# A change to a kernel

A Trainium2 kernel in raw Bass. Each change is traced through the code before it is run; then its result is given, and at the end why.

## The inputs

From the reference program:

~~~python
kernel_name = 'mk_macaron_d1_jaxref_r8_6ba0c9'
~~~

The reference program's inputs, by name, type and shape:

~~~text
L0_attn_x: float32 [8, 512, 128]
L0_attn_w_qkv: float32 [384, 128]
L0_attn_w_out: float32 [128, 128]
L0_ffn_cn_w1: float32 [128, 128]
L0_ffn_cn_b1: float32 [128]
L0_ffn_cn_w2: float32 [128, 64]
L0_ffn_cn_b2: float32 [64]
L0_ffn_cn_w3: float32 [64, 32]
L0_ffn_cn_b3: float32 [32]
L0_ffn_cn_w4: float32 [32, 1]
L0_ffn_cn_b4: float32 [1]
L0_ffn_gc_w1: float32 [128, 64]
L0_ffn_gc_b1: float32 [64]
L0_ffn_gc_w2: float32 [64, 32]
L0_ffn_gc_b2: float32 [32]
L0_ffn_gc_w3: float32 [32, 1]
L0_ffn_gc_b3: float32 [1]
L0_ffn_adaptive_range: float32 [1]
~~~

## The kernel

This version passes the check below. Parts that the changes do not touch are left out, as marked.

~~~python
from contextlib import ExitStack
import concourse.bass as bass
from concourse import mybir
P = 128
F32 = mybir.dt.float32
BF16 = mybir.dt.bfloat16
ALU = mybir.AluOpType
ACT = mybir.ActivationFunctionType
AX_X = mybir.AxisListType.X
EPS = 1e-5
BASE_COUPLING = 0.1
GF_SHARE, TF_SHARE = 0.7, 0.3
CYCLES = 3
# ... lines 14 to 16 left out
def macaron_kernel(nc, x, w_qkv, w_out, cn, gc, adaptive_range, cos_t, sin_t, ident_t, out):
    B, S, D = x.shape
    H, DH = 16, D // 16
    T = S // P
    HP = H // 2
    HALF = H // 2
    PAIRS = HALF // 2
    G = B // 4
    HEAD_ROWS = TERMS * DH
    MAX_ROW = 2 * HEAD_ROWS
    ROWS = MAX_ROW + 6
    SCALE = float(DH) ** -0.5
    VC = 32
    (w1, b1, w2, b2, w3, b3, w4, b4), (g1, gb1, g2, gb2, g3, gb3) = cn, gc
    with ExitStack() as ctx:
        def sb(name, shape, dt=F32):
            return ctx.enter_context(nc.sbuf_tensor(name, shape, dt))
        def sem(name):
            return ctx.enter_context(nc.semaphore(name))
        ps = ctx.enter_context(nc.psum_tensor("ps", [P, 8, 512], F32))
        xs = sb("xs", [P, B, T, D])
        st = sb("st", [P, B, T, D])
# ... lines 39 to 55 left out
        big = sb("big", [P, 8, T * S])
        by_group = big[:].rearrange("p (g j) (b s) -> p g j b s", g=G, b=4)
        xT, h1 = by_group[:, :, 0], by_group[:, :, 1]
        tmp = big[:].rearrange("p (g j) (b t d) -> p g j b t d", g=G, b=4, t=T)[:, :, 2]
        h2, h3 = by_group[:, :, 3, 0:2], by_group[:, :, 3, 2]
        wnat = big[:, 7, 3 * S:3 * S + 4 * D].rearrange("p (a d) -> p a d", a=4)
        probs = big
        xn = st[:, 0:2]
# ... lines 64 to 69 stand in the diff
        rc, rd = sb("rc", [P, S]), sb("rd", [P, S])
        parts = sb("parts", [P, 2, 3, S], BF16)
        qst = sb("qst", [ROWS, 2, HP, S], BF16)
        kst = sb("kst", [ROWS, 2, HP, 2, S], BF16)
        orow = sb("orow", [3, S], BF16)
        vst = sb("vst", [P, 2, T, H, VC])
        nmax = sb("nmax", [P, 2, T, 2, PAIRS])
        nres = sb("nres", [P, T, 2, PAIRS])
        nparts = sb("nparts", [P, T, 2, 3, PAIRS], BF16)
        mrow = sb("mrow", [6 * PAIRS, S], BF16)
        rden = sb("rden", [P, T, H])
        S_ = {}
        for name in (
            "ident_in half_ready ln_var x_in0 x_in1 x_in2 x_in3 w_in w1_in cst_in wc_in st_out setup_dve setup_pool ones_dma ident_ready halves "
            "wT_ready wT_copied ln_stats ln_mv ln_rstd ln_out x_new first_q "
            "xn_ready xT_ready xnT_done q_ready q_done k_ready k_done v_ready v_done swapped rope_a rope_b "
            "rope_c part1 res1 part2 parts_ready fill0 fill1 st_ready st_used s_ready s_used "
            "exp_done pv_ready pv_used pv_step n1 nr1 n2 n3 maxT_ready maxT_done mrow_out0 mrow_out1 "
            "oT_ready oT_rden oT_used on_done onT_ready onT_done proj_ready proj_done kept0 kept1"
        ).split():
            S_[name] = sem(name)
        for g in range(G):
            for name in "T_ready T_copied L1_ready h1_done L2_ready h2_done L3_ready h3_done L4_ready th_done cs0 cs1 cs_ready mul_done upd_dve mul_pool upd_pool gh1_ready gh1_done gh2_ready gh2_done gth_ready gth_done s0_ready half_added".split():
                S_[name, g] = sem(f"{name}_{g}")
        def s(name, g=None):
            return S_[name] if g is None else S_[name, g]
        x_dram = x.rearrange("b (t p) d -> p b t d", p=P)
        out_dram = out.rearrange("b (t p) d -> p b t d", p=P)
        col = lambda v: v.rearrange("(p a) -> p a", a=1)
        def waits_for(eng, semaphore, count):
            if not isinstance(count, int) or count > 0:
                eng.wait_ge(semaphore, count)
        block = ctx.enter_context(nc.Block())
# ... lines 103 to 108 stand in the diff
            for i in (-1, 0, 1):
                iteration(i, i % 2, i, i)
            with eng.Fori(1, B // 2 - 1) as j:
# ... lines 112 to 117 stand in the diff
            return ps[:, (g + step) % 2, 0:4]
        def coupling(g, k, a):
            v = cs[:, g, a:a + 2, k]
            return v.rearrange("p u t -> p t u").unsqueeze(3).to_broadcast([P, k.stop - k.start, 2, 32])
        @block.sync
        def _(sp):
            def load_x(pair):
                sp.dma_start(xs[:, 2 * pair:2 * pair + 2], x_dram[:, 2 * pair:2 * pair + 2])\
                    .then_inc(s(f"x_in{pair}"), 16)
            load_x(0)
            sp.dma_start(ident[:], ident_t).then_inc(s("ident_in"), 16)
            sp.dma_start(w1s[:], w1).then_inc(s("w1_in"), 16)
            sp.dma_start(b1s[:], col(b1)).then_inc(s("w1_in"), 16)
            load_x(1)
            sp.wait_ge(s("setup_dve"), 1)
# ... lines 133 to 141 left out
            for dst, src in jobs:
                sp.dma_start(dst, src).then_inc(s("wc_in"), 16)
            load_x(2)
            load_x(3)
            sp.dma_start(wnat[:, 3], w_out).then_inc(s("w_in"), 16)
            for j in range(2):
                src = w_qkv[j * D:(j + 1) * D].rearrange("(f hp par d) c -> par f d hp c", f=2, par=2, d=DH)
                for par in range(2):
                    for f in range(2):
                        r = 64 * par + 32 * f
                        sp.dma_start(wnat[r:r + 32, j], src[par, f]).then_inc(s("w_in"), 16)
            sp.dma_start(wnat[:, 2], w_qkv[2 * D:3 * D]).then_inc(s("w_in"), 16)
            sp.dma_start(cosb[:], cos_t).then_inc(s("cst_in"), 16)
            sp.dma_start(sinb[:], sin_t).then_inc(s("cst_in"), 16)
            sp.wait_ge(s("setup_pool"), 1)
            for q in range(2):
                for par in range(2):
# ... lines 159 to 165 stand in the diff
                        if (Q_PARTS, K_PARTS)[k][t] == part:
# ... lines 167 to 205 stand in the diff
            sp.wait_ge(s("st_out"), 16 * B)
        @block.gpsimd
        def _(pool):
            nc.gpsimd.memset(minus_half[:], -0.5).then_inc(s("half_ready"), 1)
            def multiply(it, g):
                pool.wait_ge(s("cs_ready", g), it + 1)
                b, k = 4 * g + 3, slice(3 * T, 4 * T)
                for a in range(2):
                    last = nc.gpsimd.tensor_tensor(
# ... lines 215 to 218 left out
            def update(it, g):
                multiply(it, g)
                pool.wait_ge(s("mul_pool", g), it + 1)
                nc.gpsimd.tensor_tensor(st[:, 4 * g + 3], st[:, 4 * g + 3], tmp[:, g, 3], ALU.add)\
# ... lines 223 to 227 left out
            def cycles(n):
                with pool.Fori(0, CYCLES - 1) as c:
                    for g in range(G):
                        update(CYCLES * n + c, g)
            def rope_and_split(b, k):
                n = 2 * b + k - 1
                pool.wait_ge(s("q_done" if k == 0 else "k_done"), b + 1)
                nc.gpsimd.tensor_tensor(ra[:], qkf[:, k], cosb[:], ALU.mult).then_inc(s("rope_a"), 1)
                pool.wait_ge(s("swapped"), n + 2)
                nc.gpsimd.tensor_tensor(rb[:], qksw[:, k], sinb[:], ALU.mult).then_inc(s("rope_b"), 1)
# ... lines 238 to 245 stand in the diff
                nc.gpsimd.tensor_tensor(rd[:], rc[:], parts[:, k, 0], ALU.subtract).then_inc(s("res1"), 1)
                nc.gpsimd.tensor_tensor(parts[:, k, 1], rc[:], parts[:, k, 0], ALU.subtract).then_inc(s("part2"), 1)
                pool.wait_ge(s("res1"), n + 1)
                pool.wait_ge(s("part2"), n + 1)
                nc.gpsimd.tensor_tensor(parts[:, k, 2], rd[:], parts[:, k, 1], ALU.subtract)\
                    .then_inc(s("parts_ready"), 1)
            def iteration(i, q, first, last):
                if first >= 0 and last <= B - 3:
                    invert(LN_CALLS + i + 2, slice(q, q + 1))
                    rope_and_split(i + 2, 0)
                    rope_and_split(i + 2, 1)
            pool.wait_ge(s("half_ready"), 1)
            for pair in range(LN_CALLS):
                invert(pair, slice(2 * pair, 2 * pair + 2))
            nc.gpsimd.memset(orow[:], 1.0)
            nc.gpsimd.memset(kst[:].rearrange("p q h e c -> p (q h e c)").bitcast(F32), 0.0)\
                .then_inc(s("setup_pool"), 1)
            cycles(0)
            multiply(CYCLES - 1, 0)
            invert(LN_CALLS, slice(0, 1))
            pool.wait_ge(s("cst_in"), 32)
            rope_and_split(0, 1)
            invert(LN_CALLS + 1, slice(1, 2))
            multiply(CYCLES - 1, 1)
            rope_and_split(1, 0)
            rope_and_split(1, 1)
            pipeline(pool, iteration)
            for pair in range(LN_CALLS):
                invert(LN_CALLS + B + pair, slice(2 * pair, 2 * pair + 2))
            cycles(1)
            for g in range(G):
                multiply(2 * CYCLES - 1, g)
        @block.vector
        def _(dve):
# ... lines 280 to 283 left out
            nc.vector.memset(vst[:].rearrange("p q t h c -> p (q t h) c")[:, :, DH:DH + 1], 1.0)\
# ... lines 285 to 290 left out
            def token_variance(call, slots):
# ... lines 292 to 296 left out
                nc.vector.tensor_scalar(var[:, slots], mv[:, slots, :, 1], EPS, None, ALU.add)\
                    .then_inc(s("ln_var"), 1)
            def normalise_tokens(src, dst, slot, ready):
                for t in range(T):
                    last = nc.vector.tensor_scalar(dst[:, t], src[:, t], mv[:, slot, t, 0:1], rstd[:, slot, t:t + 1],
                                                   ALU.subtract, ALU.mult)
                last.then_inc(ready, 1)
            def pair_variance(n, pair):
                call, slots = (LN_CALLS + B) * n + pair, slice(2 * pair, 2 * pair + 2)
                if n == 0:
                    dve.wait_ge(s(f"x_in{pair}"), 16)
                token_stats(call, [xs[:, 2 * pair], xs[:, 2 * pair + 1]], slots)
                dve.wait_ge(s("ln_stats"), call + 1)
                token_variance(call, slots)
            def pair_normalise(n, pair):
                dve.wait_ge(s("ln_rstd"), (LN_CALLS + B) * n + pair + 1)
                for b in (2 * pair, 2 * pair + 1):
                    normalise_tokens(xs[:, b], st[:, b], b, s("ln_out"))
# ... lines 315 to 321 left out
            def couple(it, g):
                dve.wait_ge(s("th_done", g), it + 1)
                waits_for(dve, s("mul_pool", g), it)
                nc.vector.scalar_tensor_tensor(
                    cs[:, g, 0].rearrange("p (b t) -> p b t", b=4), th[:, g], ar_tf[:],
                    s0[:, 4 * g:4 * g + 4].unsqueeze(2).to_broadcast([P, 4, T]), ALU.mult, ALU.add)\
# ... lines 328 to 332 left out
            def multiply(g, k):
                for a in range(2):
                    last = nc.vector.tensor_tensor(
# ... lines 336 to 338 left out
                last.then_inc(s("mul_done", g), 1)
            def update(it, g):
# ... lines 341 to 343 left out
                for k in range(3):
                    dve.wait_ge(s("mul_done", g), 3 * it + k + 1)
                    nc.vector.tensor_tensor(st[:, 4 * g + k], st[:, 4 * g + k], tmp[:, g, k], ALU.add)\
                        .then_inc(s("upd_dve", g), 1)
            def add_half(v, b):
                x_b = xs[:, b].rearrange("p t d -> p (t d)")
                return nc.vector.scalar_tensor_tensor(x_b, v.rearrange("p t d -> p (t d)"), 0.5, x_b,
                                                      ALU.mult, ALU.add)
            def add_state(n, g):
                for k in range(4):
                    if k < 3:
                        dve.wait_ge(s("upd_dve", g), 3 * (CYCLES - 1) * (n + 1) - 2 + k)
                    else:
                        dve.wait_ge(s("upd_pool", g), (CYCLES - 1) * (n + 1))
                    add_half(st[:, 4 * g + k], 4 * g + k).then_inc(s("half_added", g), 1)
            def finish(n, g, k):
                if k < 3:
                    dve.wait_ge(s("mul_done", g), 3 * (CYCLES * (n + 1) - 1) + k + 1)
                else:
                    dve.wait_ge(s("mul_pool", g), CYCLES * (n + 1))
                dve.wait_ge(s("half_added", g), 4 * n + k + 1)
                add_half(tmp[:, g, k], 4 * g + k).then_inc(s("x_new"), 1)
            def cycles(n):
                for c in range(CYCLES - 1):
                    for g in range(G):
                        if c == 0:
                            dve.wait_ge(s("gth_done", g), n + 1)
                            nc.vector.tensor_scalar(s0[:, 4 * g:4 * g + 4], gth[:, 4 * g:4 * g + 4], ar_gf[:],
                                                    BASE_COUPLING, ALU.mult, ALU.add).then_inc(s("s0_ready", g), 1)
                            dve.wait_ge(s("s0_ready", g), n + 1)
# ... lines 374 to 382 stand in the diff
            def split_max(b, half):
                n = 2 * b + half
                dve.wait_ge(s("s_used"), 2 * (b * H + (half + 1) * HALF))
                waits_for(dve, s("maxT_ready"), n)
                m = nmax[:, half]
                nc.vector.tensor_copy(nparts[:, :, :, 0], m).then_inc(s("n1"), 1)
                dve.wait_ge(s("n1"), n + 1)
                nc.vector.tensor_tensor(nres[:], m, nparts[:, :, :, 0], ALU.subtract).then_inc(s("nr1"), 1)
                dve.wait_ge(s("nr1"), n + 1)
                nc.vector.tensor_copy(nparts[:, :, :, 1], nres[:]).then_inc(s("n2"), 1)
                dve.wait_ge(s("n2"), n + 1)
                nc.vector.tensor_tensor(nparts[:, :, :, 2], nres[:], nparts[:, :, :, 1], ALU.subtract)\
                    .then_inc(s("n3"), 1)
            def normalise(i, lt):
                n = (i - 1) * T + lt
                dve.wait_ge(s("oT_ready"), n + 1)
                o = ps[:, 7, :].rearrange("p (h c) -> p h c", c=VC)
                nc.vector.reciprocal(rden[:, lt, :], o[:, :, DH]).then_inc(s("oT_rden"), 1)
                dve.wait_ge(s("oT_rden"), n + 1)
                waits_for(dve, s("onT_ready"), i - 1)
                nc.vector.tensor_tensor(on[:, lt].rearrange("p (h d) -> p h d", d=DH), o[:, :, 0:DH],
                                        rden[:, lt].unsqueeze(2).to_broadcast([P, H, DH]), ALU.mult)\
                    .then_inc(s("oT_used"), 1)
            def residual(i):
                dve.wait_ge(s("proj_ready"), i)
                nc.vector.tensor_tensor(batch_of(xs, i - 1), ps[:, 7, :], batch_of(xs, i - 1), ALU.add)\
                    .then_inc(s("proj_done"), 1)
            def batch_of(v, b):
                if isinstance(b, int):
                    return v[:, b].rearrange("p t d -> p (t d)")
                return v[:].rearrange("p b t d -> p (b t d)")[:, bass.ds(b * (T * D), T * D)]
            def swap(b, k):
# ... lines 415 to 430 stand in the diff
                        dve.wait_ge(s("ln_rstd"), LN_CALLS + b + 1)
                        waits_for(dve, s("xT_ready"), b - 1)
# ... lines 433 to 450 stand in the diff
                dve.wait_ge(s("ln_stats"), LN_CALLS + b + 1)
                token_variance(LN_CALLS + b, slice(b, b + 1))
            def first_normalise(b):
                dve.wait_ge(s("ln_rstd"), LN_CALLS + b + 1)
                normalise_tokens(xs[:, b], xn[:, b], b, s("xn_ready"))
            def rope_and_split_first_q():
                fa, fb, fc, fd = (xT[:, 0, j] for j in range(4))
                dve.wait_ge(s("cst_in"), 32)
                dve.wait_ge(s("q_done"), 1)
                swap(0, 0)
                nc.vector.tensor_tensor(fa, qkf[:, 0], cosb[:], ALU.mult).then_inc(s("first_q"), 1)
                dve.wait_ge(s("k_done"), 1)
                swap(0, 1)
                dve.wait_ge(s("swapped"), 1)
# ... lines 465 to 476 stand in the diff
                pair_normalise(0, pair)
            halves()
            for pair in range(LN_CALLS // 2, LN_CALLS):
                pair_variance(0, pair)
            for pair in range(LN_CALLS // 2, LN_CALLS):
                pair_normalise(0, pair)
            nc.vector.tensor_copy(ident_bf[:], ident[:]).then_inc(s("ident_ready"), 1)
            dve.wait_ge(s("halves"), 1)
            cycles(0)
# ... lines 486 to 498 stand in the diff
            couple(CYCLES - 1, 1)
            for k in range(3):
                multiply(1, k)
            for k in range(4):
                finish(0, 1, k)
            for k in range(2):
                dve.wait_ge(s("qk"[k] + "_done"), 2)
# ... lines 506 to 516 stand in the diff
            dve.wait_ge(s("proj_done"), B)
            pair_variance(1, LN_CALLS - 1)
            pair_normalise(1, LN_CALLS - 1)
            cycles(1)
            for g in range(G):
                couple(2 * CYCLES - 1, g)
                for k in range(3):
                    multiply(g, k)
                for k in range(4):
                    finish(1, g, k)
        @block.scalar
        def _(act):
            def evacuate(dst, src):
                return nc.scalar.activation(dst, src, ACT.Copy)
            def turned(it, g, first=False):
                for k in range(4):
                    act.wait_ge(s("T_ready", g), 4 * it + k + 1)
                    nc.scalar.activation(xT[:, g, k], ps[:, 4 * g + k, :], ACT.Copy,
                                         accum_out=gm[:, 4 * g + k:4 * g + k + 1] if first else None)\
                        .then_inc(s("T_copied", g), 1)
            def gelu1(it, g, ks):
                for k in ks:
                    act.wait_ge(s("L1_ready", g), 4 * it + k + 1)
                    nc.scalar.activation(h1[:, g, k], ps[:, 4 * g + k, :], ACT.Gelu, bias=b1s[:])\
                        .then_inc(s("h1_done", g), 1)
            def gelu2(it, g, ks=(0, 1)):
                for k in ks:
                    act.wait_ge(s("L2_ready", g), 2 * it + k + 1)
                    nc.scalar.activation(h2[:, g, k], ps[:, 4 * g + k, :], ACT.Gelu, bias=b2s[:])\
                        .then_inc(s("h2_done", g), 1)
            def gelu3(it, g):
                act.wait_ge(s("L3_ready", g), it + 1)
                nc.scalar.activation(h3[:, g], ps[:, 4 * g + 2, :], ACT.Gelu, bias=b3s[:]).then_inc(s("h3_done", g), 1)
            def tanh(it, g):
                act.wait_ge(s("L4_ready", g), it + 1)
                nc.scalar.activation(th[:, g].rearrange("p b t -> p t b"),
                                     ps[:, 4 * g + 3, 0:4 * T].rearrange("p (t b) -> p t b", b=4),
# ... lines 554 to 566 left out
            def first_cycle(n):
                it = CYCLES * n
# ... lines 569 to 591 left out
            def feed_forward(n):
                first_cycle(n)
                with act.Fori(1, CYCLES) as c:
                    it = CYCLES * n + c
# ... lines 596 to 601 left out
                gelu3(CYCLES * n + CYCLES - 1, 1)
                tanh(CYCLES * n + CYCLES - 1, 1)
            def exps(i, u):
                for mt in range(T):
                    act.wait_ge(s("st_ready"), (i * H + u) * T + mt + 1)
                    if mt == 0 and u % 4 == 0:
                        waits_for(act, s("pv_ready"), 4 * i + u // 4 - 1)
                    nc.scalar.activation(probs[:, u % 8, S * mt:S * (mt + 1)], ps[:, mt % 2, :],
                                         ACT.Exp, scale=SCALE).then_inc(s("exp_done"), 1)
            def take_pv(i, q, u):
# ... lines 612 to 615 left out
                waits_for(act, s("oT_ready"), T * (b - (g == 0)))
                evacuate(output_T(g, (q if b is i else 1 - q)), ps[:, 6, :]).then_inc(s("pv_used"), 1)
            def iteration(i, q, first, last):
                for u in range(H):
                    if first >= 0 and last <= B - 1:
                        exps(i, u)
                    if first >= 0 and last <= B - 3:
                        b = i + 2
                        if u == 2:
                            act.wait_ge(s("xT_ready"), b + 1)
                            evacuate(xnT[:, q], ps[:, 7, :]).then_inc(s("xnT_done"), 1)
                        if u in (3, 4):
                            k = u - 3
                            act.wait_ge(s("qk"[k] + "_ready"), b + 1)
# ... lines 630 to 643 stand in the diff
                            take_pv(i, q, u + 1)
            def take_onT(i):
# ... lines 646 to 656 stand in the diff
            for b in range(2):
                act.wait_ge(s("xT_ready"), b + 1)
                evacuate(xnT[:, b], ps[:, 0, :]).then_inc(s("xnT_done"), 1)
                for k in range(2):
                    act.wait_ge(s("qk"[k] + "_ready"), b + 1)
                    if b == 1 and k == 0:
                        act.wait_ge(s("first_q"), 2)
                    if b == 1 and k == 1:
                        act.wait_ge(s("rope_b"), 1)
                    evacuate(qkf[:, k], ps[:, 1 - k, :]).then_inc(s("qk"[k] + "_done"), 1)
            pipeline(act, iteration)
            iteration(B - 1, 1, B - 1, B - 1)
# ... lines 669 to 671 left out
        def _(pe):
            def turn(it, n, g, k, first):
                if first:
                    pe.wait_ge(s("ln_out"), B * n + 4 * g + k + 1)
                elif k < 3:
# ... lines 677 to 679 left out
                for t in range(T):
                    last = nc.tensor.transpose(ps[:, 4 * g + k, P * t:P * t + P], st[:, 4 * g + k, t], ident[:])
                last.then_inc(s("T_ready", g), 1)
            def layer1(it, g, ks):
                for k in ks:
                    pe.wait_ge(s("T_copied", g), 4 * it + k + 1)
                    nc.tensor.matmul(ps[:, 4 * g + k, :], w1s[:], xT[:, g, k], start=True, stop=True)\
                        .then_inc(s("L1_ready", g), 1)
            def layer2(it, g, pairs=(0, 1)):
                for pr in pairs:
                    pe.wait_ge(s("h1_done", g), 4 * it + 2 * pr + 2)
                    for k in range(2):
                        last = nc.tensor.matmul(ps[64 * k:64 * k + 64, 4 * g + pr, :], w2s[:], h1[:, g, 2 * pr + k],
                                                start=True, stop=True)
                    last.then_inc(s("L2_ready", g), 1)
            def layer3(it, g):
                pe.wait_ge(s("h2_done", g), 2 * it + 2)
                for pr in range(2):
                    last = nc.tensor.matmul(ps[64 * pr:64 * pr + 64, 4 * g + 2, :], w3s[:], h2[:, g, pr],
                                            start=True, stop=True)
                last.then_inc(s("L3_ready", g), 1)
            def layer4(it, g):
                pe.wait_ge(s("h3_done", g), it + 1)
                for t in range(T):
                    last = nc.tensor.matmul(ps[:, 4 * g + 3, 4 * t:4 * t + 4], h3[:, g, P * t:P * t + P], w4s[:],
                                            start=True, stop=True)
                last.then_inc(s("L4_ready", g), 1)
            def global1(n, g):
                pe.wait_ge(s("T_copied", g), 4 * CYCLES * n + 4)
                if g == 0:
                    pe.wait_ge(s("h2_done", 0), 2 * CYCLES * n + 1)
# ... lines 711 to 722 left out
            def first_cycle(n):
                it = CYCLES * n
                def between(u):
                    if n == 1:
                        side_work(B, 0, u, B, B)
                for k in range(4):
                    turn(it, n, 0, k, True)
                if n == 0:
                    pe.wait_ge(s("w1_in"), 32)
                for k in range(4):
                    layer1(it, 0, (k,))
                    between(7 + k)
# ... lines 735 to 743 stand in the diff
                layer4(it, 0)
                pe.wait_ge(s("halves"), 1)
                global3(n, 0)
                for k in range(4):
                    turn(it, n, 1, k, True)
                layer1(it, 1, (0, 1))
# ... lines 750 to 752 left out
                layer2(it, 1)
                global3(n, 1)
            def feed_forward(n):
                first_cycle(n)
                with pe.Fori(1, CYCLES) as c:
                    it = CYCLES * n + c
                    for g in range(G):
# ... lines 760 to 767 left out
                        layer2(it, g)
                layer3(CYCLES * n + CYCLES - 1, 1)
                layer4(CYCLES * n + CYCLES - 1, 1)
            def scores_T(i, q, u, mt):
                n = (i * H + u) * T + mt
                if u % HALF == 0 and mt == 0:
                    pe.wait_ge(s(f"mrow_out{u // HALF}"), 16 * i + 16)
                waits_for(pe, s("exp_done"), n - 1)
# ... lines 776 to 787 stand in the diff
                g = u // 4 - 1
                b, qb = (i, q) if g >= 0 else (i - 1, 1 - q)
                g, mt = g % 4, u % 4
                if mt == 0:
                    pe.wait_ge(s("exp_done"), (4 * b + g + 1) * 4 * T)
                    waits_for(pe, s("pv_used"), 4 * b + g)
                    if g == 0:
                        pe.wait_ge(s("v_done"), b + 1)
                for j in range(4):
                    h = 4 * g + j
                    last = nc.tensor.matmul(ps[32 * j:32 * j + 32, 6, :], vst[:, qb, mt, h, :],
# ... lines 799 to 801 left out
            def project(b, w, ready, xq):
                nc.tensor.matmul(ps[:, 7, :], wT[:, w], xnT[:, xq], start=True, stop=True).then_inc(s(ready), 1)
            def turn_max(b, half):
                pe.wait_ge(s("n3"), 2 * b + half + 1)
                for t in range(T):
                    last = nc.tensor.transpose(ps[0:6 * PAIRS, 7, 0:S // 2].bitcast(BF16)[:, P * t:P * t + P],
                                               nparts[:, t].rearrange("p a k h -> p (a k h)"), ident_bf[:])
                last.then_inc(s("maxT_ready"), 1)
            def side_work(i, q, u, first, last_i):
                a_on = first >= 0 and last_i <= B - 3
                c_on = first >= 1
                if u == 2 and a_on:
                    b = i + 2
                    waits_for(pe, s("proj_done"), i - 1)
                    waits_for(pe, s("maxT_done"), 2 * (i + 1) - 1)
                    waits_for(pe, s("v_done"), i + 1)
                    waits_for(pe, s("k_done"), i + 2)
                    pe.wait_ge(s("xn_ready"), b + 1)
                    for t in range(T):
                        last = nc.tensor.transpose(ps[:, 7, P * t:P * t + P], xn[:, q, t], ident[:])
# ... lines 822 to 828 left out
                if u == 5 and first >= 0 and last_i <= B - 1:
                    waits_for(pe, s("k_done"), i + 3 if a_on else 0)
                    waits_for(pe, s("proj_done"), i - 1 if not a_on else 0)
                    turn_max(i, 1)
                if u == 6 and first >= -1 and last_i <= B - 2:
                    waits_for(pe, s("k_done"), i + 3 if a_on else 0)
                    waits_for(pe, s("maxT_done"), 2 * i + 2 if first >= 0 else 0)
                    for t in range(T):
                        last = nc.tensor.matmul(ps[:, 7, P * t:P * t + P], xnT[:, 1 - q, P * t:P * t + P], wT[:, 2],
                                                start=True, stop=True)
                    last.then_inc(s("v_ready"), 1)
                if c_on and 7 <= u < 7 + T:
                    lt = u - 7
                    if lt == 0:
                        pe.wait_ge(s("pv_used"), 4 * i)
                        waits_for(pe, s("proj_done"), i - 1)
                        waits_for(pe, s("v_done"), i + 2 if last_i <= B - 2 else 0)
                        waits_for(pe, s("maxT_done"), 2 * i + 2 if last_i <= B - 1 else 0)
                    waits_for(pe, s("oT_used"), T * (i - 1) + lt)
# ... lines 848 to 873 stand in the diff
                            scores_T(i, q, u, t)
                        if s_on:
                            scores(i, q, u, t)
                    if pv_on:
                        products(i, q, u)
                    for t in (2, 3):
                        if st_on:
                            scores_T(i, q, u, t)
                        if s_on:
                            scores(i, q, u, t)
                    side_work(i, q, u, first, last)
# ... lines 885 to 887 left out
            for j in range(4):
                last = nc.tensor.transpose(ps[:, 1, P * j:P * j + P], wnat[:, j], ident[:])
            last.then_inc(s("wT_ready"), 1)
            for b in range(2):
                pe.wait_ge(s("xn_ready"), b + 1)
                waits_for(pe, s("k_done"), b)
                for t in range(T):
                    last = nc.tensor.transpose(ps[:, 0, P * t:P * t + P], xn[:, b, t], ident[:])
# ... lines 896 to 899 left out
                waits_for(pe, s("q_done"), b)
                for k in range(2):
                    nc.tensor.matmul(ps[:, 1 - k, :], wT[:, k], xnT[:, b], start=True, stop=True)\
                        .then_inc(s("qk"[k] + "_ready"), 1)
            pe.wait_ge(s("th_done", 1), CYCLES)
# ... lines 905 to 907 left out
            pipeline(pe, iteration)
            iteration(B - 1, 1, B - 1, B - 1)
# ... lines 910 to 917 left out
def shape_constants(S, D, H):
    import numpy as np
    dh = D // H
    half = dh // 2
    inv_freq = (np.float32(1.0) / np.float32(10000.0) ** (np.arange(half, dtype=np.float32) / np.float32(half)))
    ang = np.arange(S, dtype=np.float32)[:, None] * inv_freq.astype(np.float32)[None, :]
    cos, sin = np.cos(ang).astype(np.float32).T, np.sin(ang).astype(np.float32).T
    cos = np.tile(np.repeat(np.concatenate([cos, cos]), H // 4, axis=0), (4, 1))
    sin = np.tile(np.repeat(np.concatenate([-sin, sin]), H // 4, axis=0), (4, 1))
    return (np.ascontiguousarray(cos), np.ascontiguousarray(sin), np.eye(128, dtype=np.float32))
def kernel(**inputs):
# ... lines 929 to 939 left out
    B, S, D = inputs['L0_attn_x'].shape
# ... lines 941 to 945 left out
~~~

## The check

Each version is built for the chip and then run in the instruction-level simulator with its race detector on. The run must end, and the outputs must be finite and agree with the reference within bounds. A version can fail by a data race, a semaphore race, a deadlock, NaN or inf, wrong values, a read of memory that it has not written, or a refusal by the build. The simulator fills memory that was never written with NaN and refuses most reads of bytes that still belong to an earlier tile.

## Change 1, to the kernel above

~~~diff
--- before.py
+++ after.py
@@ -64,6 +64,7 @@
         ra, rb = st[:, 2].rearrange("p t d -> p (t d)"), st[:, 3].rearrange("p t d -> p (t d)")
         oT = st[:, 4:8].rearrange("p g t d -> p g (t d)")
         oT0 = sb("oT0", [P, S])
+        first_parts = big[:, 1, :].bitcast(BF16).rearrange("p (k a s) -> p k a s", k=2, a=4)
         on, onT = sb("on", [P, T, D]), sb("onT", [P, S])
         xnT = sb("xnT", [P, 2, S])
         qkf, qksw = sb("qkf", [P, 2, S]), sb("qksw", [P, 2, S])
@@ -103,6 +104,7 @@
         WC_DMAS = 21
         SWAP_ROWS = PAIRS * DH // 2
         SWAPPED = [(r + SWAP_ROWS) % (2 * SWAP_ROWS) for r in range(2 * SWAP_ROWS)]
+        LEAD = H - 4
         LN_CALLS = B // 2
         FILL = 16 * 2 * 2 * TERMS
         def pipeline(eng, iteration):
@@ -112,6 +114,10 @@
                 for q in range(2):
                     iteration(2 * j + q, q, 2, B - 3)
             iteration(B - 2, (B - 2) % 2, B - 2, B - 2)
+        def ahead(i, q, u):
+            return (i, q, u + LEAD) if u < H - LEAD else (i + 1, 1 - q, u - (H - LEAD))
+        def maxima_on(first, last, u):
+            return (first >= 0 and last <= B - 1) if u < H - LEAD else (first >= -1 and last <= B - 2)
         def output_T(g, q):
             return oT0[:] if g == 0 and q else oT[:, g]
         def global_out(g, step):
@@ -159,7 +165,7 @@
                     r = MAX_ROW + 3 * par
                     sp.dma_start(kst[r:r + 3, q, :, par, :], orow[:].unsqueeze(1).to_broadcast([3, HP, S]))\
                         .then_inc(s("ones_dma"), 16)
-            def stack_part(q, half, k, part):
+            def stack_part(q, half, k, part, source=parts):
                 pairs = slice(PAIRS * half, PAIRS * (half + 1))
                 for par in range(2):
                     for t in range(TERMS):
@@ -167,39 +173,33 @@
                             r = HEAD_ROWS * par + t * DH
                             p0 = 64 * par + PAIRS * DH * half
                             dst = kst[r:r + DH, q, pairs, par, :] if k else qst[r:r + DH, q, pairs, :]
-                            sp.dma_start(dst, parts[p0:p0 + PAIRS * DH, k, part, :]).then_inc(s(f"fill{half}"), 16)
+                            sp.dma_start(dst, source[p0:p0 + PAIRS * DH, k, part, :]).then_inc(s(f"fill{half}"), 16)
             def fill(b, q, half):
                 if half == 0:
                     sp.wait_ge(s("parts_ready"), 2 * b + 1)
-                elif not isinstance(b, int) or b >= 2:
-                    sp.wait_ge(s("st_ready"), T * H * (b - 1))
+                if not isinstance(b, int) or b >= 2:
+                    stack_free(b, half)
                 for k in range(2):
                     for part in range(3):
                         stack_part(q, half, k, part)
-            def max_rows(b, q, half):
-                sp.wait_ge(s("maxT_done"), 2 * b + half + 1)
-                sp.dma_start(qst[MAX_ROW:ROWS, q, PAIRS * half:PAIRS * (half + 1), :], mrow[:])\
-                    .then_inc(s(f"mrow_out{half}"), 16)
+            def stack_free(b, half):
+                sp.wait_ge(s("st_ready"), T * (H * (b - 2) + HALF * (half + 1)))
             def iteration(i, q, first, last):
                 if first >= 0 and last <= B - 2:
                     fill(i + 1, 1 - q, 1)
-                if first >= 0:
-                    max_rows(i, q, 1)
-                if first >= 0 and last <= B - 2:
-                    max_rows(i + 1, 1 - q, 0)
                 if first >= 0 and last <= B - 3:
                     fill(i + 2, q, 0)
             for part, done in enumerate((4, 6, 7)):
                 sp.wait_ge(s("first_q"), done)
-                stack_part(0, 0, 0, part)
+                stack_part(0, 0, 0, part, first_parts)
             for part, done in enumerate(("part1", "part2", "parts_ready")):
                 sp.wait_ge(s(done), 1)
                 stack_part(0, 0, 1, part)
-            fill(0, 0, 1)
+            for k in (1, 0):
+                for part in range(3):
+                    stack_part(0, 1, k, part, parts if k else first_parts)
             fill(1, 1, 0)
-            max_rows(0, 0, 0)
             pipeline(sp, iteration)
-            iteration(B - 1, 1, B - 1, B - 1)
             for b in range(B):
                 sp.wait_ge(s("x_new"), B + b + 1)
                 sp.dma_start(out_dram[:, b], xs[:, b]).then_inc(s("st_out"), 16)
@@ -238,8 +238,9 @@
                 pool.wait_ge(s("rope_a"), n + 1)
                 pool.wait_ge(s("rope_b"), n + 1)
                 nc.gpsimd.tensor_tensor(rc[:], ra[:], rb[:], ALU.add).then_inc(s("rope_c"), 1)
-                for half in range(2):
-                    waits_for(pool, s(f"fill{half}"), FILL * b)
+                if not (k == 0 and isinstance(b, int) and b == 1):
+                    for half in range(2):
+                        waits_for(pool, s(f"fill{half}"), FILL * b)
                 nc.gpsimd.tensor_tensor(parts[:, k, 0], ra[:], rb[:], ALU.add).then_inc(s("part1"), 1)
                 pool.wait_ge(s("rope_c"), n + 1)
                 pool.wait_ge(s("part1"), n + 1)
@@ -374,9 +375,10 @@
                         update(CYCLES * n + c, g)
                         if c == CYCLES - 2:
                             add_state(n, g)
-            def row_max(i, u, c):
-                dve.wait_ge(s("s_ready"), 2 * ((i + 1) * H + u) + c + 1)
-                half, hl = u // HALF, u % HALF
+            def row_max(i, q, u, c):
+                b, _, h = ahead(i, q, u)
+                dve.wait_ge(s("s_ready"), 2 * (b * H + h) + c + 1)
+                half, hl = h // HALF, h % HALF
                 nc.vector.tensor_reduce(nmax[:, half, 2 * c:2 * c + 2, hl % 2, hl // 2:hl // 2 + 1],
                                         ps[:, 2 + 2 * c:4 + 2 * c, :], AX_X, ALU.max, negate=True)\
                     .then_inc(s("s_used"), 1)
@@ -415,16 +417,16 @@
                 nc.vector.stream_shuffle(qksw[:, k], qkf[:, k], SWAPPED).then_inc(s("swapped"), 1)
             def iteration(i, q, first, last):
                 a_on = first >= 0 and last <= B - 3
-                s_on = first >= -1 and last <= B - 2
                 b = i + 2
                 tokens = batch_of(xs, b).rearrange("p (t d) -> p t d", t=T) if a_on else None
                 for u in range(H):
+                    s_on = maxima_on(first, last, u)
                     if a_on and u == 0:
                         token_stats(LN_CALLS + b, [tokens], slice(q, q + 1))
                     if a_on and u == 1:
                         dve.wait_ge(s("ln_stats"), LN_CALLS + b + 1)
                     if s_on:
-                        row_max(i, u, 0)
+                        row_max(i, q, u, 0)
                     if a_on and u == 1:
                         token_variance(LN_CALLS + b, slice(q, q + 1))
                     if a_on and u == 2:
@@ -433,18 +435,26 @@
                         normalise_tokens(tokens, xn[:, q], q, s("xn_ready"))
                     if first >= 1 and 8 <= u < 8 + T:
                         normalise(i, u - 8)
+                    if u == H - LEAD and first >= 0 and last <= B - 1:
+                        split_max(i, 1)
+                    if u == H - LEAD + HALF and first >= -1 and last <= B - 2:
+                        split_max(i + 1, 0)
+                    if first >= 1 and u == 13:
+                        residual(i)
                     if a_on and u in (4, 5):
                         dve.wait_ge(s("qk"[u - 4] + "_done"), b + 1)
                     if s_on:
-                        row_max(i, u, 1)
+                        row_max(i, q, u, 1)
                     if a_on and u in (4, 5):
                         swap(b, u - 4)
-                    if u == 3 and first >= 0 and last <= B - 1:
-                        split_max(i, 1)
-                    if u == HALF + 1 and s_on:
-                        split_max(i + 1, 0)
-                    if first >= 1 and u == 14:
-                        residual(i)
+                    if first >= B - 1 and last <= B - 1 and u == H - LEAD + 1:
+                        next_tokens()
+            def next_tokens():
+                dve.wait_ge(s("proj_done"), B - 2)
+                for pair in range(LN_CALLS - 1):
+                    pair_variance(1, pair)
+                for pair in range(LN_CALLS // 2):
+                    pair_normalise(1, pair)
             def first_norm(b):
                 dve.wait_ge(s("x_new"), b + 1)
                 token_stats(LN_CALLS + b, [xs[:, b]], slice(b, b + 1))
@@ -465,12 +475,12 @@
                 nc.vector.tensor_tensor(fb, qksw[:, 0], sinb[:], ALU.mult).then_inc(s("first_q"), 1)
                 dve.wait_ge(s("first_q"), 2)
                 nc.vector.tensor_tensor(fc, fa, fb, ALU.add).then_inc(s("first_q"), 1)
-                nc.vector.tensor_tensor(parts[:, 0, 0], fa, fb, ALU.add).then_inc(s("first_q"), 1)
+                nc.vector.tensor_tensor(first_parts[:, 0, 0], fa, fb, ALU.add).then_inc(s("first_q"), 1)
                 dve.wait_ge(s("first_q"), 4)
-                nc.vector.tensor_tensor(fd, fc, parts[:, 0, 0], ALU.subtract).then_inc(s("first_q"), 1)
-                nc.vector.tensor_tensor(parts[:, 0, 1], fc, parts[:, 0, 0], ALU.subtract).then_inc(s("first_q"), 1)
+                nc.vector.tensor_tensor(fd, fc, first_parts[:, 0, 0], ALU.subtract).then_inc(s("first_q"), 1)
+                nc.vector.tensor_tensor(first_parts[:, 0, 1], fc, first_parts[:, 0, 0], ALU.subtract).then_inc(s("first_q"), 1)
                 dve.wait_ge(s("first_q"), 6)
-                nc.vector.tensor_tensor(parts[:, 0, 2], fd, parts[:, 0, 1], ALU.subtract).then_inc(s("first_q"), 1)
+                nc.vector.tensor_tensor(first_parts[:, 0, 2], fd, first_parts[:, 0, 1], ALU.subtract).then_inc(s("first_q"), 1)
             for pair in range(LN_CALLS // 2):
                 pair_variance(0, pair)
             for pair in range(LN_CALLS // 2):
@@ -486,13 +496,12 @@
             couple(CYCLES - 1, 0)
             multiply(0, 0)
             finish(0, 0, 0)
+            first_norm(0)
             multiply(0, 1)
-            first_norm(0)
-            finish(0, 0, 1)
+            first_normalise(0)
             multiply(0, 2)
-            first_normalise(0)
-            finish(0, 0, 2)
-            finish(0, 0, 3)
+            for k in range(1, 4):
+                finish(0, 0, k)
             rope_and_split_first_q()
             first_norm(1)
             first_normalise(1)
@@ -506,11 +515,6 @@
                 swap(1, k)
             dve.wait_ge(s("x_new"), B)
             pipeline(dve, iteration)
-            dve.wait_ge(s("proj_done"), B - 2)
-            for pair in range(LN_CALLS - 1):
-                pair_variance(1, pair)
-            for pair in range(LN_CALLS // 2):
-                pair_normalise(1, pair)
             iteration(B - 1, 1, B - 1, B - 1)
             iteration(B, 0, B, B)
             pair_normalise(1, LN_CALLS - 2)
@@ -630,14 +634,14 @@
                             waits_for(act, s("rope_b"), 2 * b - 2 + k)
                             evacuate(qkf[:, k], ps[:, 7, :]).then_inc(s("qk"[k] + "_done"), 1)
                     if u == 5 and first >= 0 and last <= B - 1:
-                        take_max(i, 1)
-                    if u == 11 and first >= -1 and last <= B - 2:
-                        take_max(i + 1, 0)
+                        take_max(i, q, 1)
+                    if u == 13 and first >= -1 and last <= B - 2:
+                        take_max(i + 1, 1 - q, 0)
                     if u == 6 and first >= -1 and last <= B - 2:
                         act.wait_ge(s("v_ready"), i + 2)
                         evacuate(vst[:, 1 - q, :, :, 0:DH].rearrange("p t h d -> p (t h) d"),
                                  ps[:, 7, :].rearrange("p (a d) -> p a d", d=DH)).then_inc(s("v_done"), 1)
-                    if u == 12 and first >= 1:
+                    if u == 11 and first >= 1:
                         take_onT(i)
                     if u % 4 == 3:
                         if (u > 3 and first >= 0 and last <= B - 1) or (u == 3 and first >= 1):
@@ -646,11 +650,14 @@
                 act.wait_ge(s("onT_ready"), i)
                 waits_for(act, s("proj_ready"), i - 1)
                 evacuate(onT[:], ps[:, 7, :]).then_inc(s("onT_done"), 1)
-            def take_max(b, half):
+            def take_max(b, q, half):
                 n = 2 * b + half
                 act.wait_ge(s("maxT_ready"), n + 1)
                 waits_for(act, s(f"mrow_out{1 - half}"), 16 * (b + half))
                 evacuate(mrow[:], ps[0:6 * PAIRS, 7, 0:S // 2].bitcast(BF16)).then_inc(s("maxT_done"), 1)
+                act.wait_ge(s("maxT_done"), n + 1)
+                act.dma_start(qst[MAX_ROW:ROWS, q, PAIRS * half:PAIRS * (half + 1), :], mrow[:])\
+                    .then_inc(s(f"mrow_out{half}"), 16)
             feed_forward(0)
             act.wait_ge(s("wT_ready"), 1)
             evacuate(wT[:].rearrange("p a c -> p (a c)"), ps[:, 1, :]).then_inc(s("wT_copied"), 1)
@@ -735,9 +742,9 @@
                 if n == 0:
                     pe.wait_ge(s("wc_in"), 16 * WC_DMAS)
                 layer2(it, 0, (0,))
+                between(11)
+                layer2(it, 0, (1,))
                 between(12)
-                layer2(it, 0, (1,))
-                between(13)
                 global1(n, 0)
                 layer3(it, 0)
                 global2(n, 0)
@@ -776,12 +783,13 @@
                 nc.tensor.matmul(ps[:, mt % 2, :], kst[:, q, u // 2, u % 2, P * mt:P * mt + P],
                                  qst[:, q, u // 2, :], start=True, stop=True).then_inc(s("st_ready"), 1)
             def scores(i, q, u, lt):
-                if u % HALF == 0 and lt == 0:
-                    pe.wait_ge(s(f"fill{u // HALF}"), FILL * (i + 2))
+                b, qb, h = ahead(i, q, u)
+                if h % HALF == 0 and lt == 0:
+                    pe.wait_ge(s(f"fill{h // HALF}"), FILL * (b + 1))
                 if lt % 2 == 0:
-                    waits_for(pe, s("s_used"), 2 * ((i + 1) * H + u) + lt // 2 - 1)
-                mm = nc.tensor.matmul(ps[:, 2 + lt, :], qst[0:MAX_ROW, 1 - q, u // 2, P * lt:P * lt + P],
-                                      kst[0:MAX_ROW, 1 - q, u // 2, u % 2, :], start=True, stop=True)
+                    waits_for(pe, s("s_used"), 2 * (b * H + h) + lt // 2 - 1)
+                mm = nc.tensor.matmul(ps[:, 2 + lt, :], qst[0:MAX_ROW, qb, h // 2, P * lt:P * lt + P],
+                                      kst[0:MAX_ROW, qb, h // 2, h % 2, :], start=True, stop=True)
                 if lt % 2 == 1:
                     mm.then_inc(s("s_ready"), 1)
             def products(i, q, u):
@@ -848,26 +856,25 @@
                     for g in range(4):
                         last = nc.tensor.transpose(ps[:, 7, P * g:P * g + P], output_T(g, 1 - q)[:, P * lt:P * lt + P], ident[:])
                     last.then_inc(s("oT_ready"), 1)
-                if u == 11 and first >= -1 and last_i <= B - 2:
-                    waits_for(pe, s("oT_used"), T * i if c_on else 0)
-                    pe.wait_ge(s("v_done"), i + 2)
-                    turn_max(i + 1, 0)
-                if c_on and u == 12:
+                if c_on and u == 11:
                     pe.wait_ge(s("oT_used"), T * i)
-                    waits_for(pe, s("maxT_done"), 2 * i + 3 if last_i <= B - 2 else 0)
                     for t in range(T):
                         last = nc.tensor.transpose(ps[:, 7, P * t:P * t + P], on[:, t], ident[:])
                     last.then_inc(s("onT_ready"), 1)
-                if c_on and u == 13:
+                if c_on and u == 12:
                     pe.wait_ge(s("onT_done"), i)
                     for t in range(T):
                         last = nc.tensor.matmul(ps[:, 7, P * t:P * t + P], onT[:, P * t:P * t + P], wT[:, 3],
                                                 start=True, stop=True)
                     last.then_inc(s("proj_ready"), 1)
+                if u == 13 and first >= -1 and last_i <= B - 2:
+                    waits_for(pe, s("proj_done"), i if c_on else 0)
+                    pe.wait_ge(s("v_done"), i + 2)
+                    turn_max(i + 1, 0)
             def iteration(i, q, first, last):
                 for u in range(H):
                     st_on = first >= 0 and last <= B - 1
-                    s_on = first >= -1 and last <= B - 2
+                    s_on = maxima_on(first, last, u)
                     pv_on = (u >= 4 and st_on) or (u < 4 and first >= 1)
                     for t in (0, 1):
                         if st_on:
~~~

### Trace

1. Hunks in order. (a) `first_parts` is a bf16 view of `big[:, 1, :]`. (b) `LEAD = H - 4` = 12. (c) `ahead` and `maxima_on` shift row-max work by four heads. (d) SP: `stack_part` gains `source`, `fill` waits per half through `stack_free`, `max_rows` is gone, and batch 0's q comes from `first_parts`. (e) Pool: the fill waits are skipped for k=0, b=1. (f) DVE: `row_max` uses `ahead`, `split_max` moves to u=4 and 12, `residual` to 13, and `next_tokens` goes inside `iteration`. (g) DVE: the first q goes to `first_parts`; `first_norm`, `finish` and the multiplies are reordered. (h) ACT: `take_max` issues the `mrow` DMA, half 0 at u=13; `take_onT` moves to 11. (i) PE: `scores` uses `ahead`; side work is renumbered 11, 12, 13, and `between(11)`, `between(12)` follow.

2. View shape. PSUM rows of 512 give S=512, T=4, D=128, so `big[:, 1, :]` holds 2048 fp32, or 4096 bf16 = 2·4·512. That fits, and no SBUF is added. Index 1 is g=0, j=1, which is `h1[:, 0]`. Does PE still read it when DVE writes? DVE passes `couple(CYCLES - 1, 0)`, whose `th_done` wait reaches 3. That tanh follows layer4, layer3 and layer2 of the last cycle, so the h1 reads are over.

3. Who overwrites `first_parts`? `exps(0, 1)` writes `probs[:, 1]`. Could an SP DMA still be reading it for half 1? PE, in iteration -1 at u=12, runs `ahead` → (0, 0, 8) and waits `fill1 >= FILL`. `scores_T(0, ..)` comes later on PE and ACT waits for its `st_ready`. Half 0 is covered at u=4 by `fill0 >= FILL`. The reads have landed before the exp writes.

4. Can batch 1's DMAs help fill1 reach FILL? `fill(1,1,1)` itself has no wait now, and `max_rows(0,0,0)` no longer precedes it. However, `fill(1,1,0)` waits `parts_ready >= 3`. The Pool calls are (0,1), (1,0), (1,1), so the third belongs to b=1, k=1, which still waits both fills at FILL before writing. Later batches behave alike: `parts_ready >= 2b+1` follows Pool waits of FILL·b on both halves. Each count is closed before the next batch's increments are issued.

5. Skipped Pool wait. `rope_and_split(1, 0)` writes `parts[:, 0]`. Batch 0's q no longer lives there, and batch 0's k sits in `parts[:, 1]`, guarded by the k=1 call. Scratch `rc`: its readers at n=0 were waited through `res1` and `part2`. Scratch `rd`: the read at n=0 is followed by a write at n=1 on Pool. Both are elementwise over the same partitions, and before that write Pool waits for `rope_a` and `rope_b` at 2, which its own instructions after that read raise, so the read is complete.

6. `stack_free`. For b=2, half 0, it waits `st_ready >= 4·8`; half 1 waits 64. A batch's `scores` heads 12–15 run at its own u=0..3, before `scores_T` of u=15, and heads 0–7 ran in the iteration before. So both readers of that half are finished. For b=1 the q=1 slots have no earlier batch, and the ones and zeros are set before the stack parts on the SP queue through `setup_pool`; the line that waits for `ones_dma` is not printed, and the diff does not alter it.

7. Lead indices. Iteration -1: u=4..15 gives batch 0, heads 0..11. Iteration 0: u=0..3 gives heads 12..15 of batch 0, then batch 1. Iteration 7 runs only u<4, heads 12..15 of batch 7. `2 * (b * H + h)` is contiguous, and DVE and PE use the same `maxima_on`. `FILL * (b + 1)` matches the batch named.

8. `split_max(i,1)` at u=4 waits `s_used` 2(16i+16), met by u=3. `row_max(i, q, 4, 0)` just before it writes `nmax[:, 0]`, and half 0 of batch i was split at u=12 of the previous iteration. `split_max(i+1,0)` at u=12 waits 2(16(i+1)+8), met at u=11; `row_max(.., 12, 0)` writes half 1, which was already split. `nparts` reuse: half 1 waits `maxT_ready >= 2i+1` (PE u=13 of i-1), and half 0 waits 2i+2 (PE u=5).

9. Cycle check. PE u=11 waits `oT_used >= T*i`, from DVE u=11, whose `row_max(..,0)` needs scores already issued. ACT `take_onT` at u=11 follows `exps(i,11)` and needs only PE u=11. PE u=12 needs `onT_done`. DVE u=13 `residual` needs `proj_ready`, after `row_max(13,0)`, whose scores wait for DVE u=12. PE u=13 needs `proj_done >= i` and n3 from DVE u=12. ACT u=13 then takes it. Every arrow points back.

10. Bank 7. The wait on `maxT_done` 2i+3 left the onT step, but turn_max now comes last. Next user: at i ≤ 5, u=2 waits `maxT_done >= 2i+1`. At i=6 and 7 there is no such wait before `turn_max(i, 1)`; does ACT's read of half 0 race? `scores_T(i, .., 0, 0)` waits `mrow_out0 >= 16i+16`, and that DMA is issued after ACT's `maxT_done` wait. Ordered. After iteration 7, the `mrow_out1` wait at u=8 does the same.

11. `take_max`. `mrow` reuse: half 0 of b waits `mrow_out1 >= 16b`, half 1 waits `mrow_out0 >= 16(b+1)`. The DMA read is behind `act.wait_ge(s("maxT_done"), n + 1)`, so the ACT write is complete. The ACT queue may issue DMAs. The rows it overwrites in `qst` were last read by batch b-2; ACT has waited a later `st_ready`. At i=-1, q=1 gives slot 0, which is batch 0's.

12. Startup DVE order. `first_normalise(0)` writes `st[:, 0]` before `finish` 1..3. `finish(0,0,0)` waited `mul_done` and `half_added` for k=0; remaining finishes use `st` only through `half_added` already issued and `tmp`. The operands of `multiply` are left out in part; by `update`, state k pairs with tmp k. Pool supplies `ln_rstd` after `multiply(CYCLES-1,0)`, which needs only `couple`.

13. `next_tokens` at u=5 of iteration 7 waits `proj_done >= 6`, met by `residual(6)`. Pairs 0..2 cover batches 0..5, written by residuals 1..6. Pool's inverts need only `ln_var`. `turn(6, 1, 0, ..)` into banks 2 and 3 waits `ln_out`, which follows the last `row_max` at u=3. The `between(11)` and `between(12)` places hold the same two pieces of work as before, beside the unprinted ACT lines.

14. Weighing: no fault was met. The riskiest new access is the half-1 DMA read of `first_parts` beneath `probs`; `pe.wait_ge(s(f"fill{h // HALF}"), FILL * (b + 1))` closes it. Remaining doubt lies in unprinted lines. The forecast is a pass.

Verdict before the run: it passes the check (chance of passing: 87 in 100).

### Result

The version failed with a data race.

~~~text
RaceCondition: Single-core race (core 0)
WRITE(st) without proper synchronization with prior op READ(st) which is DVE instruction #190, but this WRITE is only synchronized with DVE instructions through #189.
Prior Instruction I-1030 : DVE TensorTensor out=[dt.float32@big_set+5120:[[16384, 128], [128, 4], [1, 64]]] in=[dt.float32@st_set+1088:[[4096, 128], [128, 4], [1, 64]], dt.float32@cs_set+8:[[96, 128], [1, 4], [16, 2], [0, 32]]] op=AluOpType.mult 
Current Instruction I-509 :  PL TensorTensor wait:S[k_done]>=1 out=[dt.float32@st_set+1024:[[4096, 128], [1, 512]]] in=[dt.float32@qkf_set+512:[[1024, 128], [1, 512]], dt.float32@cosb_set:[[512, 128], [1, 512]]] op=AluOpType.mult  update:S[rope_a]++1
~~~

## Trying a fix

The prior read, DVE #190, starts at `st` column 1088. With 512 columns per batch this is `st[:, 2]`, second half, going to `big` column 5120, `tmp[:, 0, 2]`: the last instruction of `multiply(0, 2)`. The current write is Pool's `ra` in `rope_and_split(0, 1)`, at 1024, the same slot; it waits only `k_done >= 1`. That count descends from `xn_ready` of `first_normalise(0)`. Formerly `multiply(0, 2)` preceded `first_normalise(0)`, so the chain covered the read. The change put the normalise first, leaving Pool's knowledge short of #190. The repair must order `ra` after that read. DVE's third product of the last cycle brings `mul_done` of group 0 to `3 * CYCLES`. Pool waiting for it keeps the early normalise; restoring the order would undo it.

~~~diff
--- before.py
+++ after.py
@@ -266,4 +266,5 @@
             invert(LN_CALLS, slice(0, 1))
             pool.wait_ge(s("cst_in"), 32)
+            pool.wait_ge(s("mul_done", 0), 3 * CYCLES)
             rope_and_split(0, 1)
             invert(LN_CALLS + 1, slice(1, 2))
~~~

`finish(0, 0, 2)` waits the same count, 9, so it is reached by `multiply(0, 2)`. Before that, DVE needs from Pool only `invert(LN_CALLS, ..)`, issued ahead of the new wait, so no cycle forms. Group 0's next `mul_done` increments come in `cycles(1)`, after DVE itself waited for 9. `rb` is written only after `swapped >= 2`, later on DVE. The remaining risk is a second race elsewhere in the change, which the first one hid. Chance of passing: 83 in 100.

The patched version passed the check.

The pass bears out the ordering fault. The wait cures it, giving up only the overlap of `ra` with `multiply(0, 2)`; it was not run on a chip. `first_normalise(0)` after that multiply would also mend it.

#190 is likely the first product, not "the last instruction": `cs_set+8` lies in plane 0. "only `invert(LN_CALLS, ..)`" is false: `couple` also waits `mul_pool`, raised by Pool before the new wait. The argument that no cycle forms also passes through left-out lines, those of `invert` and a part of `couple` among them; that the run ended covers them.

## Why change 1 failed

The overview page of the Trainium skill has the engines running in parallel, ordered only through semaphores. A wait on a compute instruction's increment therefore covers the instruction that raised it, the compute its queue ran before it and what those had waited for, and nothing issued after on that queue. Before the change, DVE's queue order ahead of `xn_ready`, carried to Pool by the chain from it to `k_done`, protected the scratch.

A chip has the same hazard. The PE and ACT work in between makes an actual hit improbable (not run).

The trace in hindsight. Step 12 went wrong. It took up the moved lines and checked that "`first_normalise(0)` writes `st[:, 0]` before `finish` 1..3", then went on to `tmp` and `half_added`. It never asked what the old place of `multiply(0, 2)` had been ordering on another engine. It checked the reorder only against DVE's own instructions and the `ln_rstd` that Pool supplies to them.

Step 5 looked at the scratch of a later Pool call, `rope_and_split(1, 0)`, and covered `parts`, `rc` and `rd`. The first two writes of every such call, `ra` and `rb`, were passed over, although the line `ra, rb = st[:, 2]...` is printed as context in the first hunk.

Following `k_done` back to `xn_ready` and listing the DVE instructions now after it would have shown the fault: Pool's printed startup held no wait on `mul_done`, which the patched version adds. Step 14 named the `first_parts` read as the riskiest access, which the message does not concern. Step 13 has a slip that its argument does not rest on: `it = CYCLES * n` is 3 for n=1, so the call it writes as `turn(6, 1, 0, ..)` is `turn(3, 1, 0, ..)`.

To carry over. When an instruction that raises a semaphore is moved earlier on its queue, list the instructions it has overtaken and check whether a waiter down that semaphore's chain overwrites what they read, or reads or overwrites what they write, with no other wait to order it, aliases included.
